# A change to a kernel

A Trainium2 kernel in raw Bass. Each change is traced through the code before it is run; then its result is given, and at the end why.

## The inputs

From the reference program:

~~~python
kernel_name = 'mk_sandwich_d1_jaxref_r8_5503b9'
~~~

The reference program's inputs, by name, type and shape:

~~~text
L0_attn_inputs: float32 [1, 2048, 512]
L0_attn_conv_w: float32 [3, 512, 384]
L0_attn_conv_b: float32 [384]
L0_attn_wq: float32 [128, 16, 64]
L0_attn_bq: float32 [16, 64]
L0_attn_wk: float32 [128, 16, 64]
L0_attn_bk: float32 [16, 64]
L0_attn_wv: float32 [128, 16, 64]
L0_attn_bv: float32 [16, 64]
L0_attn_wo: float32 [16, 64, 128]
L0_attn_bo: float32 [128]
L0_attn_proj_w: float32 [128, 512]
L0_attn_proj_b: float32 [512]
L0_ffn_W: float32 [512, 512]
L0_ffn_b: float32 [512]
L0_ffn_A: float32 [8, 16, 512]
L0_ffn_B: float32 [8, 512, 16]
L0_ffn_router_W: float32 [8, 512]
L0_ffn_router_b: float32 [8]
~~~

## The kernel

This version passes the check below. Parts that the changes do not touch are left out, as marked.

~~~python
from contextlib import ExitStack
import concourse.bass as bass
from concourse import mybir
F32 = mybir.dt.float32
F32R = mybir.dt.float32r
BF16 = mybir.dt.bfloat16
ALU = mybir.AluOpType
ACT = mybir.ActivationFunctionType
AX_X = mybir.AxisListType.X
P = 128
EPS = 1e-5
MASKED = -1e9
# ... lines 13 to 20 left out
):
    _, L, D = x.shape
    C, H, E = wq.shape
    TAPS = conv_w.shape[0]
    NE, R = lora_a.shape[:2]
    KT = D // P
    NBLK = L // P
    GB = 4
    GT = GB * P
    NG = NBLK // GB
    NP = H // 2
    NK = TAPS * KT
# ... lines 33 to 39 left out
    with ExitStack() as ctx:
        def sb(name, shape, dt=F32, scope=ctx):
            return scope.enter_context(nc.sbuf_tensor(name, shape, dt))
        def bank(name):
            return ctx.enter_context(nc.psum_tensor(name, [P, 512], F32))
        def sem(name):
            return ctx.enter_context(nc.semaphore(name))
        x1 = sb("x1", [P, NBLK, D])
# ... lines 48 to 57 stand in the diff
        acc = sb("acc", [P, D])
        ones = sb("ones", [P, P])
        ph1 = ExitStack()
        cw_hi = sb("cw_hi", [P, NK, 3 * C], F32R, ph1)
        cw_lo = sb("cw_lo", [P, NK, 3 * C], F32R, ph1)
# ... lines 63 to 89 left out
        wv_hi, wv_lo = sb("wv_hi", [P, H * E], F32R), sb("wv_lo", [P, H * E], F32R)
        wo_hi, wo_lo = sb("wo_hi", [P, NP, C], F32R), sb("wo_lo", [P, NP, C], F32R)
        pj_hi, pj_lo = sb("pj_hi", [P, D], F32R), sb("pj_lo", [P, D], F32R)
        NB = 3 * NP + 3 + 1
        bias_rows, biases, bq_sc = sb("bias_rows", [NB, P]), sb("biases", [P, NB]), sb("bq_sc", [P, NP])
        bk_sb, bv_sb = biases[:, NP:2 * NP], biases[:, 2 * NP:3 * NP]
        conv_bias, bo_sb = biases[:, 3 * NP:3 * NP + 3], biases[:, 3 * NP + 3:NB]
        pb_sb = sb("pb_sb", [P, D])
        ident16 = sb("ident16", [P, P], BF16)
        mask16 = sb("mask16", [P, 4 * P], BF16)
# ... lines 100 to 110 stand in the diff
        probs = sb("probs", [P, 2, 8, P])
        pT = sb("pT", [P, 8, P])
        ctx_hi, ctx_lo = sb("ctx_hi", [P, 2, GT], F32R), sb("ctx_lo", [P, 2, GT], F32R)
        o_hi, o_lo = sb("o_hi", [P, GT], F32R), sb("o_lo", [P, GT], F32R)
        S_BANK = [bank("scores0"), bank("scores1")]
        Q_BANK, K_BANK = bank("proj_q"), bank("proj_k")
# ... lines 117 to 124 stand in the diff
        out_done = [sem(f"out_done{i}") for i in range(GB)]
        pool_const, dve_const, bias_done = sem("pool_const"), sem("dve_const"), sem("bias_done")
        bias_full = sem("bias_full")
        w_hi_done, w_split = sem("w_hi_done"), sem("w_split")
        edge_zero, edge_step, edge_n, edge_full = sem("edge_zero"), sem("edge_step"), sem("edge_n"), sem("edge_full")
        edge_hi_done, edge_split = sem("edge_hi_done"), sem("edge_split")
        edge_var, edge_rstd = sem("edge_var"), sem("edge_rstd")
        ln1_raw, ln1_stats, ln1_var, ln1_rstd = sem("ln1_raw"), sem("ln1_stats"), sem("ln1_var"), sem("ln1_rstd")
# ... lines 133 to 140 stand in the diff
        pv_full, ctx_hi_done, ctx_split, o_used = sem("pv_full"), sem("ctx_hi_done"), sem("ctx_split"), sem("o_used")
        oacc_full, o_hi_done, o_split, pj_full, pj_evac = sem("oacc_full"), sem("o_hi_done"), sem("o_split"), sem("pj_full"), sem("pj_evac")
        lno_raw, lno_stats, lno_var, lno_rstd = sem("lno_raw"), sem("lno_stats"), sem("lno_var"), sem("lno_rstd")
        on_ready, x1_ready = sem("on_ready"), sem("x1_ready")
        ln2_raw, ln2_stats, ln2_var, ln2_rstd, ln2_kept = sem("ln2_raw"), sem("ln2_stats"), sem("ln2_var"), sem("ln2_rstd"), sem("ln2_kept")
        xm_ready, acc_done = sem("xm_ready"), sem("acc_done")
# ... lines 147 to 152 left out
        y_full, y_ready, y_raw, y_stats, y_var, y_rstd = sem("y_full"), sem("y_ready"), sem("y_raw"), sem("y_stats"), sem("y_var"), sem("y_rstd")
# ... lines 154 to 171 left out
        NW = len(splits)
        def landing(i):
# ... lines 174 to 179 stand in the diff
        block = ctx.enter_context(nc.Block())
# ... lines 181 to 214 left out
        def rsqrt_chain(pool, n, stats_sem, var_sem, done_sem, count, mv, ve, rs, half):
            pool.wait_ge(stats_sem, count)
            nc.gpsimd.tensor_tensor(ve, mv, eps_sb[0:ve.shape[0], 0:n], ALU.add).then_inc(var_sem, 1)
            pool.wait_ge(var_sem, count)
            nc.gpsimd.tensor_tensor(rs, ve, half, ALU.pow).then_inc(done_sem, 1)
        @block.gpsimd
        def _(pool):
            nc.gpsimd.memset(edge[:, :], 0.0).then_inc(edge_zero, 1)
            nc.gpsimd.memset(ident[:, :], 0.0).then_inc(pool_const, 1)
            nc.gpsimd.memset(neg_half[:, :], -0.5).then_inc(pool_const, 1)
            nc.gpsimd.memset(eps_sb[:, :], EPS).then_inc(pool_const, 1)
# ... lines 226 to 241 stand in the diff
                                    pattern=[[0, 4], [-1, P]], channel_multiplier=1).then_inc(pool_const, 1)
            nc.gpsimd.affine_select(out=rowmask[:, 0:1], in_=rowmask[:, 0:1], compare_op=ALU.is_ge, fill=0.0,
                                    base=-Q_START, pattern=[[0, 1]], channel_multiplier=1).then_inc(pool_const, 1)
            nc.gpsimd.affine_select(out=rowmask[:, NBLK - 1:NBLK], in_=rowmask[:, NBLK - 1:NBLK],
                                    compare_op=ALU.is_ge, fill=0.0, base=P - 1 + Q_END, pattern=[[0, 1]],
                                    channel_multiplier=-1).then_inc(pool_const, 1)
            def halo(g, at_edge):
                pool.wait_ge(edge_split, 1)
# ... lines 250 to 259 stand in the diff
                    for h in range(2):
                        pool.wait_ge(rinv_ready, 16 * g + (2 * p + h + 1))
                        part = probs[:, p % 2, 4 * h:4 * h + 4, :]
# ... lines 263 to 288 stand in the diff
            nc.gpsimd.affine_select(out=expert[:, :], in_=expert[:, :], compare_op=ALU.is_ge, fill=0.0, base=0,
# ... lines 290 to 293 left out
            with pool.Fori(0, NBLK // NY) as i:
# ... lines 295 to 303 stand in the diff
        @block.scalar
        def _(act):
            for n, src in enumerate((bq, bk, bv)):
                act.dma_start(bias_rows[n * NP:(n + 1) * NP, :], src.rearrange("(p two) e -> p (two e)", two=2)).then_inc(small_in, 16)
# ... lines 308 to 321 left out
            nc.scalar.activation(edge_hi[:, :, :], V_BANK[:, 0:KT * 2 * NG].rearrange("p (k t) -> p k t", k=KT),
                                 ACT.Copy).then_inc(edge_hi_done, 1)
            act.wait_ge(bias_full, 1)
            nc.scalar.activation(biases[:, :], S_BANK[0][:, 0:NB], ACT.Copy).then_inc(bias_done, 1)
            nc.scalar.activation(bq_sc[:, :], S_BANK[0][:, 0:NP], ACT.Copy, scale=SCALE).then_inc(bias_done, 1)
# ... lines 327 to 385 stand in the diff
            for k in range(KT):
                act.wait_ge(wT_full, k + 1)
                nc.scalar.activation(wT[:, k, :], T_BANK[k % 2][:, :], ACT.Copy).then_inc(wT_ready, 1)
# ... lines 389 to 406 left out
            with act.Fori(0, NBLK // 2) as i:
                n0 = 2 * i
                for s in range(2):
# ... lines 410 to 417 stand in the diff
                dve.wait_ge(raw, count)
            def x_block(n):
# ... lines 420 to 435 stand in the diff
                nc.vector.tensor_tensor(xt_lo[:, :, 1 + b * P:1 + (b + 1) * P], bk[:, :].rearrange("p (k t) -> p k t", k=KT),
                                        xt_hi[:, :, 1 + b * P:1 + (b + 1) * P].bitcast(F32), ALU.subtract).then_inc(xt_split, 1)
# ... lines 438 to 443 left out
            ln1_statistics(0)
            dve.wait_ge(edge_in, 16 * (2 * NG - 2))
# ... lines 446 to 458 stand in the diff
                                    edge_hi[:, :, :].bitcast(F32), ALU.subtract).then_inc(edge_split, 1)
            for i in range(GB, NW):
                split_lo(i)
# ... lines 462 to 479 stand in the diff
                                        op=ALU.max, axis=AX_X, negate=True).then_inc(nmax_ready, 1)
# ... lines 481 to 560 stand in the diff
            def stat(n, c):
                if type(n) is int:
                    return stats2[:, n, c:c + 1]
# ... lines 564 to 595 left out
            def y_statistics(n, s, n_done):
                dve.wait_ge(y_full, n + 1)
                if n_done is not None:
# ... lines 599 to 610 stand in the diff
                for s in range(NY):
# ... lines 612 to 626 left out
        def _(pe):
            def three(bank_ap, lhs_hi, lhs_lo, rhs_hi, rhs_lo, start, stop):
                nc.tensor.matmul(bank_ap, lhs_hi, rhs_hi, start=start, stop=False)
                nc.tensor.matmul(bank_ap, lhs_hi, rhs_lo, start=False, stop=False)
# ... lines 631 to 637 stand in the diff
                pe.wait_ge(xn_ready, b + 1)
                if b >= 2:
                    pe.wait_ge(xt_split, b - 1)
# ... lines 641 to 647 left out
            nc.tensor.transpose(S_BANK[0][:, 0:NB], bias_rows[:, :], ident[0:NB, 0:NB]).then_inc(bias_full, 1)
            pe.wait_ge(bias_done, 2)
# ... lines 650 to 678 stand in the diff
                    if h == 0 and p > 0:
                        pe.wait_ge(ptA_ready, 8 * g + p)
                    if h == 1 and p > 0:
                        pe.wait_ge(ptB_ready, 8 * g + p)
# ... lines 683 to 700 stand in the diff
                if p == 0 and not first:
                    pe.wait_ge(o_split, g)
# ... lines 703 to 753 stand in the diff
            group(NG - 1, False, True)
            pe.wait_ge(ffn_in, 16 * N_FFN)
            for k in range(KT):
                if k >= 2:
                    pe.wait_ge(wT_ready, k - 1)
                for t in range(KT):
                    last = nc.tensor.transpose(T_BANK[k % 2][:, t * P:(t + 1) * P], w_raw[:, t, k * P:(k + 1) * P], ident[:, :])
                last.then_inc(wT_full, 1)
            for t in range(KT):
                last = nc.tensor.transpose(V_BANK[:, t * P:(t + 1) * P], b_raw[:, t, :, :].rearrange("p e r -> p (e r)"), ident[:, :])
            last.then_inc(bT_full, 1)
            for k in range(KT):
                last = nc.tensor.transpose(S_BANK[0][:, k * NE:(k + 1) * NE], r_raw[:, k * P:(k + 1) * P], ident[0:NE, 0:NE])
            last.then_inc(bT_full, 1)
            pe.wait_ge(acc_done, NBLK)
            for k in range(KT):
                last = nc.tensor.matmul(O_BANK[:, k * P:(k + 1) * P], acc[:, k * P:(k + 1) * P], ones[:, :], start=True, stop=True)
# ... lines 771 to 829 left out
~~~

## The check

Each version is built for the chip and then run in the instruction-level simulator with its race detector on. The run must end, and the outputs must be finite and agree with the reference within bounds. A version can fail by a data race, a semaphore race, a deadlock, NaN or inf, wrong values, a read of memory that it has not written, or a refusal by the build. The simulator fills memory that was never written with NaN and refuses most reads of bytes that still belong to an earlier tile.

## Change 1, to the kernel above

~~~diff
--- before.py
+++ after.py
@@ -48,10 +48,12 @@
         rows = sb("rows", [P, GB, D])
         ident = sb("ident", [P, P])
         stats2 = sb("stats2", [P, NBLK, 2])
-        bn_raw = sb("bn_raw", [P, GB, 6])
-        bn_mv = sb("bn_mv", [P, GB, 2])
-        var_eps = sb("var_eps", [P, GB])
-        rstd = sb("rstd", [P, GB])
+        def norm_set(name):
+            return (sb(f"{name}_raw_sb", [P, GB, 6]), sb(f"{name}_mv", [P, GB, 2]), sb(f"{name}_ve", [P, GB]),
+                    sb(f"{name}_rs", [P, GB]))
+        raw_1, mv_1, ve_1, rs_1 = norm_set("in")
+        raw_o, mv_o, ve_o, rs_o = norm_set("attn")
+        raw_2, mv_2, ve_2, rs_2 = norm_set("mid")
         neg_half, eps_sb = sb("neg_half", [P, GB]), sb("eps_sb", [P, GB])
         rowmask = sb("rowmask", [P, NBLK])
         mrstd = sb("mrstd", [P, GB])
@@ -100,11 +102,11 @@
         edge = sb("edge", [2 * NG, D])
         edge_bn, edge_mv = sb("edge_bn", [2 * NG, 6]), sb("edge_mv", [2 * NG, 2])
         edge_hi, edge_lo = sb("edge_hi", [P, KT, 2 * NG], F32R), sb("edge_lo", [P, KT, 2 * NG], F32R)
+        xn = sb("xn", [P, 2, D])
         xt_hi, xt_lo = sb("xt_hi", [P, KT, GT + 2], F32R), sb("xt_lo", [P, KT, GT + 2], F32R)
         qkv_hi, qkv_lo = sb("qkv_hi", [P, 3, GT], F32R), sb("qkv_lo", [P, 3, GT], F32R)
         vh = sb("vh", [P, GB, H * E])
-        q_hi, q_lo = sb("q_hi", [P, GT], F32R), sb("q_lo", [P, GT], F32R)
-        k_hi, k_lo = sb("k_hi", [P, GB, 2, P], F32R), sb("k_lo", [P, GB, 2, P], F32R)
+        qT, kT = sb("qT", [P, 2, GT]), sb("kT", [P, 2, GT])
         nmax = sb("nmax", [P, 2, 8])
         rsum = sb("rsum", [P, 2, 8])
         rinv = sb("rinv", [P, 2, 8])
@@ -117,8 +119,9 @@
         T_BANK = [bank("trans0"), bank("trans1")]
         V_BANK = bank("context")
         O_BANK = bank("attn_out")
-        CONV_BANK = [T_BANK[0], T_BANK[1], V_BANK]
-        PJ_BANK = [Q_BANK, K_BANK]
+        CONV_BANK = [Q_BANK, K_BANK, V_BANK]
+        VH_BANK = [T_BANK[0], T_BANK[1], V_BANK]
+        PJ_BANK = S_BANK
         x_first, x_rest, edge_in, small_in = sem("x_first"), sem("x_rest"), sem("edge_in"), sem("small_in")
         w_in = [sem(f"w_in{i}") for i in range(4)]
         ffn_in = sem("ffn_in")
@@ -133,8 +136,7 @@
         xn_ready, xt_full, xt_hi_done, xt_split = sem("xn_ready"), sem("xt_full"), sem("xt_hi_done"), sem("xt_split")
         halo_done, conv_full, qkv_hi_done, qkv_split = sem("halo_done"), sem("conv_full"), sem("qkv_hi_done"), sem("qkv_split")
         v_full, vh_ready = sem("v_full"), sem("vh_ready")
-        q_full, k_full, q_hi_done, k_hi_done = sem("q_full"), sem("k_full"), sem("q_hi_done"), sem("k_hi_done")
-        q_split, k_split = sem("q_split"), sem("k_split")
+        q_full, k_full, q_ready, k_ready = sem("q_full"), sem("k_full"), sem("q_ready"), sem("k_ready")
         s_full, nmax_ready, exp_done, rinv_ready = sem("s_full"), sem("nmax_ready"), sem("exp_done"), sem("rinv_ready")
         pn_ready, t_full = sem("pn_ready"), sem("t_full")
         ptA_ready, ptB_ready = sem("ptA_ready"), sem("ptB_ready")
@@ -174,6 +176,7 @@
             return vh[:, i % 4, 0:splits[i][2]]
         CH = [2, 0, 1]
         X_SLOTS = [3, 4, 5, 6]
+        QK_AFTER = [1, 5]
         LORA_BANK = [T_BANK[0], T_BANK[1], V_BANK, S_BANK[1]]
         N_SMALL = 6
         N_FFN = KT + 5
@@ -226,16 +229,14 @@
             pool.wait_ge(pool_const, 3)
             nc.gpsimd.affine_select(out=ident[:, :], in_=ident[:, :], compare_op=ALU.not_equal, fill=1.0,
                                     base=0, pattern=[[-1, P]], channel_multiplier=1).then_inc(pool_const, 1)
-            rsqrt_chain(pool, GB, ln1_stats, ln1_var, ln1_rstd, 1, bn_mv[:, :, 1], var_eps[:, :], rstd[:, :], neg_half[:, :])
+            rsqrt_chain(pool, GB, ln1_stats, ln1_var, ln1_rstd, 1, mv_1[:, :, 1], ve_1[:, :], rs_1[:, :], neg_half[:, :])
             rsqrt_chain(pool, 1, edge_n, edge_var, edge_rstd, 1, edge_mv[:, 1:2], edge_bn[:, 0:1], edge_bn[:, 1:2],
                         neg_half[0:2 * NG, 0:1])
             pool.wait_ge(pool_const, 4)
             nc.gpsimd.tensor_copy(ident16[:, :], ident[:, :]).then_inc(pool_const, 1)
             nc.gpsimd.memset(mask16[:, :], 0.0).then_inc(pool_const, 1)
             nc.gpsimd.memset(rowmask[:, :], 1.0).then_inc(pool_const, 1)
-            nc.gpsimd.memset(acc[:, :], 0.0).then_inc(pool_const, 1)
-            nc.gpsimd.memset(ones[:, :], 1.0).then_inc(pool_const, 1)
-            pool.wait_ge(pool_const, 9)
+            pool.wait_ge(pool_const, 7)
             nc.gpsimd.affine_select(out=mask16[:, :].rearrange("p (a k) -> p a k", k=P),
                                     in_=mask16[:, :].rearrange("p (a k) -> p a k", k=P),
                                     compare_op=ALU.is_ge, fill=MASKED, base=0,
@@ -250,10 +251,29 @@
                 for dst, src in ((xt_hi, edge_hi), (xt_lo, edge_lo)):
                     nc.gpsimd.tensor_copy(dst[:, :, 0:GT + 2:GT + 1], src[:, :, at_edge]).then_inc(halo_done, 1)
             halo(0, slice(0, 2))
-            def group(g, last):
-                if not last:
-                    rsqrt_chain(pool, GB, ln1_stats, ln1_var, ln1_rstd, g + 2, bn_mv[:, :, 1], var_eps[:, :],
-                                rstd[:, :], neg_half[:, :])
+            def x1_sums(g1, before):
+                for b in range(GB):
+                    pool.wait_ge(on_ready, before + (b + 1))
+                    xb = x1[:, bass.ds(4 * g1 + b, 1), :].rearrange("p a d -> p (a d)")
+                    nc.gpsimd.tensor_tensor(xb, xb, rows[:, b, :], ALU.add).then_inc(x1_ready, 1)
+            def x1_scales(g1, n):
+                rsqrt_chain(pool, GB, ln2_stats, ln2_var, ln2_rstd, n, mv_2[:, :, 1], ve_2[:, :],
+                            rs_2[:, :], neg_half[:, :])
+                pool.wait_ge(ln2_rstd, n)
+                nc.gpsimd.tensor_tensor(mrstd[:, :], rs_2[:, :], rowmask[:, bass.ds(4 * g1, 4)], ALU.mult).then_inc(ln2_kept, 1)
+                nc.gpsimd.tensor_copy(stats2[:, bass.ds(4 * g1, 4), 0], mv_2[:, :, 0]).then_inc(ln2_kept, 1)
+                nc.gpsimd.tensor_copy(stats2[:, bass.ds(4 * g1, 4), 1], rs_2[:, :]).then_inc(ln2_kept, 1)
+            def row_sums(before):
+                for b in range(GB):
+                    pool.wait_ge(xm_ready, before + (b + 1))
+                    if b > 0:
+                        pool.wait_ge(acc_done, before + b)
+                    nc.gpsimd.tensor_tensor(acc[:, :], acc[:, :], rows[:, b, :], ALU.add).then_inc(acc_done, 1)
+            def attn_scales(n):
+                rsqrt_chain(pool, GB, lno_stats, lno_var, lno_rstd, n, mv_o[:, :, 1], ve_o[:, :],
+                            rs_o[:, :], neg_half[:, :])
+            def group(g, first, last):
+                if not last:
                     pool.wait_ge(conv_full, 3 * g + 3)
                     halo(g + 1, bass.ds(2 * g + 2, 2))
                 for p in range(NP):
@@ -263,26 +283,25 @@
                         nc.gpsimd.tensor_tensor(
                             part, part, rinv[:, p % 2, 4 * h:4 * h + 4].unsqueeze(2).broadcast_to([P, 4, P]),
                             ALU.mult).then_inc(pn_ready, 1)
-                rsqrt_chain(pool, GB, lno_stats, lno_var, lno_rstd, g + 1, bn_mv[:, :, 1], var_eps[:, :],
-                            rstd[:, :], neg_half[:, :])
-                for b in range(GB):
-                    pool.wait_ge(on_ready, 4 * g + (b + 1))
-                    xb = x1[:, bass.ds(4 * g + b, 1), :].rearrange("p a d -> p (a d)")
-                    nc.gpsimd.tensor_tensor(xb, xb, rows[:, b, :], ALU.add).then_inc(x1_ready, 1)
-                rsqrt_chain(pool, GB, ln2_stats, ln2_var, ln2_rstd, g + 1, bn_mv[:, :, 1], var_eps[:, :],
-                            rstd[:, :], neg_half[:, :])
-                pool.wait_ge(ln2_rstd, g + 1)
-                nc.gpsimd.tensor_tensor(mrstd[:, :], rstd[:, :], rowmask[:, bass.ds(4 * g, 4)], ALU.mult).then_inc(ln2_kept, 1)
-                nc.gpsimd.tensor_copy(stats2[:, bass.ds(4 * g, 4), 0], bn_mv[:, :, 0]).then_inc(ln2_kept, 1)
-                nc.gpsimd.tensor_copy(stats2[:, bass.ds(4 * g, 4), 1], rstd[:, :]).then_inc(ln2_kept, 1)
-                for b in range(GB):
-                    pool.wait_ge(xm_ready, 4 * g + (b + 1))
-                    if b > 0:
-                        pool.wait_ge(acc_done, 4 * g + b)
-                    nc.gpsimd.tensor_tensor(acc[:, :], acc[:, :], rows[:, b, :], ALU.add).then_inc(acc_done, 1)
-            with pool.Fori(0, NG - 1) as g:
-                group(g, False)
-            group(NG - 1, True)
+                    if p == 0 and not first:
+                        attn_scales(g)
+                    if p == 1 and not last:
+                        rsqrt_chain(pool, GB, ln1_stats, ln1_var, ln1_rstd, g + 2, mv_1[:, :, 1], ve_1[:, :],
+                                    rs_1[:, :], neg_half[:, :])
+                    if p == 1 and not first:
+                        x1_sums(g - 1, 4 * g - 4)
+                    if p == 3 and not first:
+                        x1_scales(g - 1, g)
+                    if p == 4 and not first:
+                        row_sums(4 * g - 4)
+            group(0, True, False)
+            with pool.Fori(1, NG - 1) as g:
+                group(g, False, False)
+            group(NG - 1, False, True)
+            attn_scales(NG)
+            x1_sums(NG - 1, 4 * NG - 4)
+            x1_scales(NG - 1, NG)
+            row_sums(4 * NG - 4)
             pool.wait_ge(conv_full, 3 * NG)
             nc.gpsimd.memset(expert[:, :], 1.0).then_inc(exp_mark, 1)
             pool.wait_ge(exp_mark, 1)
@@ -295,9 +314,9 @@
                 n0 = NY * i
                 for s in range(NY):
                     pool.wait_ge(y_stats, n0 + (s + 1))
-                    nc.gpsimd.tensor_tensor(var_eps[:, s:s + 1], bn_mv[:, s, 1:2], eps_sb[:, 0:1], ALU.add).then_inc(y_var, 1)
+                    nc.gpsimd.tensor_tensor(ve_o[:, s:s + 1], mv_o[:, s, 1:2], eps_sb[:, 0:1], ALU.add).then_inc(y_var, 1)
                     pool.wait_ge(y_var, n0 + (s + 1))
-                    nc.gpsimd.tensor_tensor(rstd[:, s:s + 1], var_eps[:, s:s + 1], neg_half[:, s:s + 1], ALU.pow).then_inc(y_rstd, 1)
+                    nc.gpsimd.tensor_tensor(rs_o[:, s:s + 1], ve_o[:, s:s + 1], neg_half[:, s:s + 1], ALU.pow).then_inc(y_rstd, 1)
                     pool.wait_ge(yn_ready, n0 + (s + 1))
                     xb = x1[:, bass.ds(n0 + s, 1), :].rearrange("p a d -> p (a d)")
                     nc.gpsimd.tensor_tensor(rows[:, s, :], rows[:, s, :], xb, ALU.add).then_inc(res_ready, 1)
@@ -327,59 +346,58 @@
             for i in range(GB, NW):
                 split_hi(i)
             act.wait_ge(bias_done, 2)
-            def evac_q(g, p):
+            def evac_qk(g, p):
                 act.wait_ge(q_full, 8 * g + (p + 1))
-                nc.scalar.activation(q_hi[:, :], Q_BANK[:, :], ACT.Identity, bias=bq_sc[:, p:p + 1]).then_inc(q_hi_done, 1)
-            def evac_k(g, p):
+                nc.scalar.activation(qT[:, p % 2, :], Q_BANK[:, :], ACT.Identity, bias=bq_sc[:, p:p + 1]).then_inc(q_ready, 1)
                 act.wait_ge(k_full, 8 * g + (p + 1))
-                for h in range(2):
-                    r = slice(E * h, E * h + E)
-                    nc.scalar.activation(k_hi[r, :, h, :], K_BANK[r, :].rearrange("p (b k) -> p b k", b=GB),
-                                         ACT.Identity, bias=bk_sb[r, p:p + 1]).then_inc(k_hi_done, 1)
+                nc.scalar.activation(kT[:, p % 2, :], K_BANK[:, :], ACT.Identity, bias=bk_sb[:, p:p + 1]).then_inc(k_ready, 1)
             def exps(g, p, h):
                 act.wait_ge(nmax_ready, 16 * g + (2 * p + h + 1))
                 if p >= 2:
                     act.wait_ge(t_full, 16 * g + (2 * (p - 2) + h + 1))
-                for j in range(4):
-                    c = 4 * h + j
-                    last = nc.scalar.activation(probs[:, p % 2, c, :], S_BANK[h][:, j * P:(j + 1) * P], ACT.Exp,
+                for b in range(GB):
+                    c = 4 * h + b
+                    last = nc.scalar.activation(probs[:, p % 2, c, :], S_BANK[h][:, b * P:(b + 1) * P], ACT.Exp,
                                                 bias=nmax[:, p % 2, c:c + 1], accum_out=rsum[:, p % 2, c:c + 1])
                 last.then_inc(exp_done, 1)
+            def conv_hi(m, n):
+                act.wait_ge(conv_full, n)
+                nc.scalar.activation(qkv_hi[:, m, :], CONV_BANK[m][:, :], ACT.Identity,
+                                     bias=conv_bias[:, CH[m]:CH[m] + 1]).then_inc(qkv_hi_done, 1)
+            def context_hi(g, p):
+                act.wait_ge(pv_full, 8 * g + (p + 1))
+                if p >= 2:
+                    act.wait_ge(o_used, (NP - 1) * g + (p - 1))
+                nc.scalar.activation(ctx_hi[:, p % 2, :], V_BANK[:, :], ACT.Identity,
+                                     bias=bv_sb[:, p:p + 1]).then_inc(ctx_hi_done, 1)
             def group(g, last):
-                for m in range(3):
-                    act.wait_ge(conv_full, 3 * g + (m + 1))
-                    nc.scalar.activation(qkv_hi[:, m, :], CONV_BANK[m][:, :], ACT.Identity,
-                                         bias=conv_bias[:, CH[m]:CH[m] + 1]).then_inc(qkv_hi_done, 1)
-                evac_q(g, 0)
-                evac_k(g, 0)
                 for u in range(2 * GB):
                     act.wait_ge(v_full, 8 * g + (u + 1))
-                    nc.scalar.activation(vh[:, u // 2, (u % 2) * 512:(u % 2) * 512 + 512], T_BANK[u % 2][:, :],
+                    nc.scalar.activation(vh[:, u // 2, (u % 2) * 512:(u % 2) * 512 + 512], VH_BANK[u % 3][:, :],
                                          ACT.Copy).then_inc(vh_ready, 1)
-                for p in range(NP + 1):
-                    if p < NP:
-                        exps(g, p, 0)
-                    if p + 1 < NP:
-                        evac_q(g, p + 1)
+                    if u in QK_AFTER:
+                        evac_qk(g, QK_AFTER.index(u))
+                for p in range(NP):
+                    exps(g, p, 0)
+                    exps(g, p, 1)
+                    if p + 2 < NP:
+                        evac_qk(g, p + 2)
                     if p >= 1:
-                        act.wait_ge(t_full, 16 * g + 2 * p)
-                        nc.scalar.activation(pT[:, 4:8, :], T_BANK[1][:, :].rearrange("p (a k) -> p a k", a=4),
-                                             ACT.Copy).then_inc(ptB_ready, 1)
-                    if p + 1 < NP:
-                        evac_k(g, p + 1)
-                    if p < NP:
-                        exps(g, p, 1)
-                    if p >= 1:
-                        act.wait_ge(pv_full, 8 * g + p)
-                        if p >= 3:
-                            act.wait_ge(o_used, (NP - 1) * g + (p - 2))
-                        nc.scalar.activation(ctx_hi[:, (p - 1) % 2, :], V_BANK[:, :], ACT.Identity,
-                                             bias=bv_sb[:, p - 1:p]).then_inc(ctx_hi_done, 1)
+                        context_hi(g, p - 1)
                     if not last and p in X_SLOTS:
                         b = X_SLOTS.index(p)
                         xt_hi_part(4 * g + (GB + b + 1), b, T_BANK[0])
+                if not last:
+                    conv_hi(0, 3 * g + 4)
+                context_hi(g, NP - 1)
+                if not last:
+                    conv_hi(1, 3 * g + 5)
                 act.wait_ge(oacc_full, g + 1)
                 nc.scalar.activation(o_hi[:, :], O_BANK[:, :], ACT.Identity, bias=bo_sb[:, 0:1]).then_inc(o_hi_done, 1)
+                if not last:
+                    conv_hi(2, 3 * g + 6)
+            for m in range(3):
+                conv_hi(m, m + 1)
             with act.Fori(0, NG - 1) as g:
                 group(g, False)
             group(NG - 1, True)
@@ -410,8 +428,8 @@
                     x2_hi(n0 + (s + 1), s)
         @block.vector
         def _(dve):
-            nc.vector.memset(k_hi[:, :, :, :].bitcast(F32), 0.0).then_inc(dve_const, 1)
-            nc.vector.memset(k_lo[:, :, :, :].bitcast(F32), 0.0).then_inc(dve_const, 1)
+            nc.vector.memset(acc[:, :], 0.0).then_inc(dve_const, 1)
+            nc.vector.memset(ones[:, :], 1.0).then_inc(dve_const, 1)
             def raw_waited(raw, count):
                 count = count if type(count) is int else dve.to_reg(count)
                 dve.wait_ge(dve_const, 2)
@@ -420,16 +438,20 @@
                 if type(n) is int:
                     return x1[:, n, :]
                 return x1[:, bass.ds(n, 1), :].rearrange("p a d -> p (a d)")
+            def aggregate(raw, mv, raw_sem, count, done):
+                raw_waited(raw_sem, count)
+                for b in range(GB):
+                    last = nc.vector.bn_aggr(mv[:, b, :], raw[:, b, :])
+                last.then_inc(done, 1)
             def ln1_statistics(gg):
                 for b in range(GB):
-                    nc.vector.bn_stats(bn_raw[:, b, :], x_block(4 * gg + b)).then_inc(ln1_raw, 1)
-                raw_waited(ln1_raw, 4 * gg + GB)
-                for b in range(GB):
-                    last = nc.vector.bn_aggr(bn_mv[:, b, :], bn_raw[:, b, :])
-                last.then_inc(ln1_stats, 1)
-            def normed(gg, b):
+                    nc.vector.bn_stats(raw_1[:, b, :], x_block(4 * gg + b)).then_inc(ln1_raw, 1)
+                aggregate(raw_1, mv_1, ln1_raw, 4 * gg + GB, ln1_stats)
+            def normed(gg, b, n_free):
                 dve.wait_ge(ln1_rstd, gg + 1)
-                nc.vector.tensor_scalar(rows[:, b, :], x_block(4 * gg + b), bn_mv[:, b, 0:1], rstd[:, b:b + 1],
+                if n_free is not None:
+                    dve.wait_ge(xt_full, n_free)
+                nc.vector.tensor_scalar(xn[:, b % 2, :], x_block(4 * gg + b), mv_1[:, b, 0:1], rs_1[:, b:b + 1],
                                         ALU.subtract, ALU.mult).then_inc(xn_ready, 1)
             def xt_lo_part(n, b, bk):
                 dve.wait_ge(xt_hi_done, n)
@@ -446,13 +468,15 @@
             nc.vector.bn_stats(edge_bn[:, :], edge[:, :]).then_inc(edge_step, 1)
             dve.wait_ge(edge_step, 1)
             nc.vector.bn_aggr(edge_mv[:, :], edge_bn[:, :]).then_inc(edge_n, 1)
-            for b in range(GB):
-                normed(0, b)
+            for b in range(2):
+                normed(0, b, None)
             dve.wait_ge(edge_rstd, 1)
             nc.vector.tensor_scalar(edge[:, :], edge[:, :], edge_mv[:, 0:1], edge_bn[:, 1:2],
                                     ALU.subtract, ALU.mult).then_inc(edge_step, 1)
             for b in range(GB):
                 xt_lo_part(b + 1, b, T_BANK[b % 2])
+                if b < 2:
+                    normed(0, b + 2, b + 1)
                 split_lo(b)
             dve.wait_ge(edge_hi_done, 1)
             nc.vector.tensor_tensor(edge_lo[:, :, :], V_BANK[:, 0:KT * 2 * NG].rearrange("p (k t) -> p k t", k=KT),
@@ -462,18 +486,11 @@
             dve.wait_ge(small_in, 16 * N_SMALL)
             dve.wait_ge(bias_done, 2)
             dve.wait_ge(x_rest, 16 * (NG - 1))
-            def lo_q(g, p):
-                dve.wait_ge(q_hi_done, 8 * g + (p + 1))
-                nc.vector.scalar_tensor_tensor(out=q_lo[:, :], in0=Q_BANK[:, :], scalar=bq_sc[:, p:p + 1],
-                                               in1=q_hi[:, :].bitcast(F32), op0=ALU.add, op1=ALU.subtract).then_inc(q_split, 1)
-            def lo_k(g, p):
-                for h in range(2):
-                    r = slice(E * h, E * h + E)
-                    dve.wait_ge(k_hi_done, 16 * g + (2 * p + h + 1))
-                    nc.vector.scalar_tensor_tensor(
-                        out=k_lo[r, :, h, :], in0=K_BANK[r, :].rearrange("p (b k) -> p b k", b=GB),
-                        scalar=bk_sb[r, p:p + 1], in1=k_hi[r, :, h, :].bitcast(F32),
-                        op0=ALU.add, op1=ALU.subtract).then_inc(k_split, 1)
+            def conv_lo(m, n):
+                dve.wait_ge(qkv_hi_done, n)
+                nc.vector.scalar_tensor_tensor(
+                    out=qkv_lo[:, m, :], in0=CONV_BANK[m][:, :], scalar=conv_bias[:, CH[m]:CH[m] + 1],
+                    in1=qkv_hi[:, m, :].bitcast(F32), op0=ALU.add, op1=ALU.subtract).then_inc(qkv_split, 1)
             def row_max(g, p, h):
                 dve.wait_ge(s_full, 16 * g + (2 * p + h + 1))
                 nc.vector.tensor_reduce(nmax[:, p % 2, 4 * h:4 * h + 4], S_BANK[h][:, :].rearrange("p (a k) -> p a k", a=4),
@@ -481,80 +498,95 @@
             def row_inv(g, p, h):
                 dve.wait_ge(exp_done, 16 * g + (2 * p + h + 1))
                 nc.vector.reciprocal(rinv[:, p % 2, 4 * h:4 * h + 4], rsum[:, p % 2, 4 * h:4 * h + 4]).then_inc(rinv_ready, 1)
-            def group(g, first, last):
-                for m in range(3):
-                    dve.wait_ge(qkv_hi_done, 3 * g + (m + 1))
-                    nc.vector.scalar_tensor_tensor(
-                        out=qkv_lo[:, m, :], in0=CONV_BANK[m][:, :], scalar=conv_bias[:, CH[m]:CH[m] + 1],
-                        in1=qkv_hi[:, m, :].bitcast(F32), op0=ALU.add, op1=ALU.subtract).then_inc(qkv_split, 1)
-                lo_q(g, 0)
-                lo_k(g, 0)
-                if not first and not last:
-                    dve.wait_ge(ln2_kept, 3 * g)
-                    dve.wait_ge(acc_done, 4 * g)
-                if not last:
-                    ln1_statistics(g + 1)
-                for p in range(NP + 1):
-                    if p < NP:
-                        row_max(g, p, 0)
-                    if 1 <= p:
-                        row_inv(g, p - 1, 1)
-                    if p >= 2:
-                        ctx_lo_part(g, p - 2)
-                    if p < NP:
-                        row_max(g, p, 1)
-                    if p >= 1:
-                        dve.wait_ge(t_full, 16 * g + (2 * p - 1))
-                        nc.vector.tensor_copy(pT[:, 0:4, :], T_BANK[0][:, :].rearrange("p (a k) -> p a k", a=4)).then_inc(ptA_ready, 1)
-                    if p + 1 < NP:
-                        lo_q(g, p + 1)
-                    if p < NP:
-                        row_inv(g, p, 0)
-                    if p + 1 < NP:
-                        lo_k(g, p + 1)
-                    if not last and p + 1 in X_SLOTS:
-                        normed(g + 1, X_SLOTS.index(p + 1))
-                    if not last and p in X_SLOTS:
-                        b = X_SLOTS.index(p)
-                        xt_lo_part(4 * g + (GB + b + 1), b, T_BANK[0])
-                ctx_lo_part(g, NP - 1)
-                dve.wait_ge(o_hi_done, g + 1)
-                nc.vector.scalar_tensor_tensor(out=o_lo[:, :], in0=O_BANK[:, :], scalar=bo_sb[:, 0:1],
-                                               in1=o_hi[:, :].bitcast(F32), op0=ALU.add, op1=ALU.subtract).then_inc(o_split, 1)
-                for b in range(GB):
-                    dve.wait_ge(pj_full, 4 * g + (b + 1))
-                    nc.vector.tensor_tensor(rows[:, b, :], PJ_BANK[b % 2][:, :], pb_sb[:, :], ALU.add).then_inc(pj_evac, 1)
-                for b in range(GB):
-                    dve.wait_ge(pj_evac, 4 * g + (b + 1))
-                    nc.vector.bn_stats(bn_raw[:, b, :], rows[:, b, :]).then_inc(lno_raw, 1)
-                raw_waited(lno_raw, 4 * g + GB)
-                for b in range(GB):
-                    done = nc.vector.bn_aggr(bn_mv[:, b, :], bn_raw[:, b, :])
-                done.then_inc(lno_stats, 1)
-                dve.wait_ge(lno_rstd, g + 1)
-                for b in range(GB):
-                    nc.vector.tensor_scalar(rows[:, b, :], rows[:, b, :], bn_mv[:, b, 0:1], rstd[:, b:b + 1],
-                                            ALU.subtract, ALU.mult).then_inc(on_ready, 1)
-                for b in range(GB):
-                    dve.wait_ge(x1_ready, 4 * g + (b + 1))
-                    nc.vector.bn_stats(bn_raw[:, b, :], x_block(4 * g + b)).then_inc(ln2_raw, 1)
-                raw_waited(ln2_raw, 4 * g + GB)
-                for b in range(GB):
-                    done = nc.vector.bn_aggr(bn_mv[:, b, :], bn_raw[:, b, :])
-                done.then_inc(ln2_stats, 1)
-                dve.wait_ge(ln2_kept, 3 * g + 1)
-                for b in range(GB):
-                    nc.vector.tensor_scalar(rows[:, b, :], x_block(4 * g + b), bn_mv[:, b, 0:1], mrstd[:, b:b + 1],
-                                            ALU.subtract, ALU.mult).then_inc(xm_ready, 1)
-            def ctx_lo_part(g, p):
+            def probs_back(g, p, h):
+                dve.wait_ge(t_full, 16 * g + (2 * p + h + 1))
+                nc.vector.tensor_copy(pT[:, 4 * h:4 * h + 4, :], T_BANK[h][:, :].rearrange("p (a k) -> p a k", a=4)
+                                      ).then_inc(ptA_ready if h == 0 else ptB_ready, 1)
+            def context_lo(g, p):
                 dve.wait_ge(ctx_hi_done, 8 * g + (p + 1))
                 nc.vector.scalar_tensor_tensor(out=ctx_lo[:, p % 2, :], in0=V_BANK[:, :], scalar=bv_sb[:, p:p + 1],
                                                in1=ctx_hi[:, p % 2, :].bitcast(F32), op0=ALU.add,
                                                op1=ALU.subtract).then_inc(ctx_split, 1)
+            def attn_statistics(n):
+                for b in range(GB):
+                    nc.vector.bn_stats(raw_o[:, b, :], rows[:, b, :]).then_inc(lno_raw, 1)
+                aggregate(raw_o, mv_o, lno_raw, 4 * n, lno_stats)
+            def attn_norm(n):
+                dve.wait_ge(lno_rstd, n)
+                for b in range(GB):
+                    nc.vector.tensor_scalar(rows[:, b, :], rows[:, b, :], mv_o[:, b, 0:1], rs_o[:, b:b + 1],
+                                            ALU.subtract, ALU.mult).then_inc(on_ready, 1)
+            def x1_statistics(n, before):
+                for b in range(GB):
+                    dve.wait_ge(x1_ready, before + (b + 1))
+                    nc.vector.bn_stats(raw_2[:, b, :], x_block(before + b)).then_inc(ln2_raw, 1)
+                aggregate(raw_2, mv_2, ln2_raw, 4 * n, ln2_stats)
+            def x1_averaged(n, before):
+                dve.wait_ge(ln2_kept, 3 * n)
+                for b in range(GB):
+                    nc.vector.tensor_scalar(rows[:, b, :], x_block(before + b), mv_2[:, b, 0:1], mrstd[:, b:b + 1],
+                                            ALU.subtract, ALU.mult).then_inc(xm_ready, 1)
+            def group(g, first, last):
+                for p in range(NP):
+                    if p >= 1:
+                        row_inv(g, p - 1, 1)
+                    if p >= 2:
+                        context_lo(g, p - 2)
+                    row_max(g, p, 0)
+                    row_max(g, p, 1)
+                    if p >= 1:
+                        probs_back(g, p - 1, 0)
+                        probs_back(g, p - 1, 1)
+                    row_inv(g, p, 0)
+                    if p == 0 and not first:
+                        attn_statistics(g)
+                    if p == 1 and not first:
+                        attn_norm(g)
+                    if p == 1 and not last:
+                        ln1_statistics(g + 1)
+                    if p == 3 and not first:
+                        x1_statistics(g, 4 * g - 4)
+                    if p == 4 and not first:
+                        x1_averaged(g, 4 * g - 4)
+                    if not last and p + 1 in X_SLOTS:
+                        b = X_SLOTS.index(p + 1)
+                        normed(g + 1, b, 4 * g + (b + 3))
+                    if not last and p in X_SLOTS:
+                        b = X_SLOTS.index(p)
+                        xt_lo_part(4 * g + (GB + b + 1), b, T_BANK[0])
+                row_inv(g, NP - 1, 1)
+                context_lo(g, NP - 2)
+                if not last:
+                    conv_lo(0, 3 * g + 4)
+                probs_back(g, NP - 1, 0)
+                probs_back(g, NP - 1, 1)
+                context_lo(g, NP - 1)
+                if not last:
+                    conv_lo(1, 3 * g + 5)
+                dve.wait_ge(o_hi_done, g + 1)
+                nc.vector.scalar_tensor_tensor(out=o_lo[:, :], in0=O_BANK[:, :], scalar=bo_sb[:, 0:1],
+                                               in1=o_hi[:, :].bitcast(F32), op0=ALU.add, op1=ALU.subtract).then_inc(o_split, 1)
+                if not last:
+                    conv_lo(2, 3 * g + 6)
+                if not first:
+                    dve.wait_ge(acc_done, 4 * g)
+                for b in range(GB):
+                    dve.wait_ge(pj_full, 4 * g + (b + 1))
+                    nc.vector.tensor_tensor(rows[:, b, :], PJ_BANK[b % 2][:, :], pb_sb[:, :], ALU.add).then_inc(pj_evac, 1)
+                if last:
+                    dve.wait_ge(pj_evac, 4 * NG)
+                else:
+                    dve.wait_ge(pj_evac, 4 * g + GB)
+            for m in range(3):
+                conv_lo(m, m + 1)
             group(0, True, False)
             with dve.Fori(1, NG - 1) as g:
                 group(g, False, False)
             group(NG - 1, False, True)
+            attn_statistics(NG)
+            attn_norm(NG)
+            x1_statistics(NG, 4 * NG - 4)
+            x1_averaged(NG, 4 * NG - 4)
             def x2_norm(n, s):
                 nc.vector.tensor_scalar(x2n[:, s, :], x_block(n), stat(n, 0), stat(n, 1),
                                         ALU.subtract, ALU.mult).then_inc(x2_ready, 1)
@@ -599,12 +631,12 @@
                     dve.wait_ge(out_done[s], n_done)
                 nc.vector.tensor_tensor(rows[:, s, :], Y_BANK[s % 2][:, :], y_bias[:, :], ALU.add).then_inc(y_ready, 1)
                 dve.wait_ge(y_ready, n + 1)
-                nc.vector.bn_stats(bn_raw[:, s, :], rows[:, s, :]).then_inc(y_raw, 1)
+                nc.vector.bn_stats(raw_o[:, s, :], rows[:, s, :]).then_inc(y_raw, 1)
                 raw_waited(y_raw, n + 1)
-                nc.vector.bn_aggr(bn_mv[:, s, :], bn_raw[:, s, :]).then_inc(y_stats, 1)
+                nc.vector.bn_aggr(mv_o[:, s, :], raw_o[:, s, :]).then_inc(y_stats, 1)
             def y_norm(n, s):
                 dve.wait_ge(y_rstd, n + 1)
-                nc.vector.tensor_scalar(rows[:, s, :], rows[:, s, :], bn_mv[:, s, 0:1], rstd[:, s:s + 1],
+                nc.vector.tensor_scalar(rows[:, s, :], rows[:, s, :], mv_o[:, s, 0:1], rs_o[:, s:s + 1],
                                         ALU.subtract, ALU.mult).then_inc(yn_ready, 1)
             x2_lo(1, 0)
             def ffn_rows(n0, rounds, first, last):
@@ -631,7 +663,7 @@
                 return nc.tensor.matmul(bank_ap, lhs_lo, rhs_hi, start=False, stop=stop)
             def x_transposes(bk, b):
                 for k in range(KT):
-                    last = nc.tensor.transpose(bk[:, k * P:(k + 1) * P], rows[:, b, k * P:(k + 1) * P], ident[:, :])
+                    last = nc.tensor.transpose(bk[:, k * P:(k + 1) * P], xn[:, b % 2, k * P:(k + 1) * P], ident[:, :])
                 last.then_inc(xt_full, 1)
             pe.wait_ge(pool_const, 4)
             for b in range(GB):
@@ -650,29 +682,45 @@
             pe.wait_ge(w_split, NH)
             pe.wait_ge(edge_split, 1)
             pe.wait_ge(dve_const, 2)
-            pe.wait_ge(pool_const, 12)
-            def project_qk(g, p, w_wait):
-                if w_wait:
-                    pe.wait_ge(w_split, w_wait)
-                if p > 0:
-                    pe.wait_ge(q_split, 8 * g + p)
-                    pe.wait_ge(k_split, 16 * g + 2 * p)
+            pe.wait_ge(pool_const, 10)
+            def convolve(m, gg, before):
+                if m == 0:
+                    pe.wait_ge(xt_split, 4 * gg + GB)
+                    pe.wait_ge(halo_done, 2 * gg + 2)
+                if before is not None:
+                    pe.wait_ge((q_ready, k_ready, ctx_split)[m], 8 * before)
+                for k in range(NK):
+                    c = slice(CH[m] * P, (CH[m] + 1) * P)
+                    t = slice(k // KT, k // KT + GT)
+                    done = three(CONV_BANK[m][:, :], cw_hi[:, k, c], cw_lo[:, k, c], xt_hi[:, k % KT, t],
+                                 xt_lo[:, k % KT, t], k == 0, k == NK - 1)
+                done.then_inc(conv_full, 1)
+            def project_qk(g, p):
+                if p == 0:
+                    pe.wait_ge(qkv_split, 3 * g + 3)
+                else:
+                    pe.wait_ge(q_ready, 8 * g + p)
+                    pe.wait_ge(k_ready, 8 * g + p)
                 c = slice(p * P, (p + 1) * P)
                 three(Q_BANK[:, :], wq_hi[:, c], wq_lo[:, c], qkv_hi[:, 1, :], qkv_lo[:, 1, :], True, True).then_inc(q_full, 1)
                 three(K_BANK[:, :], wk_hi[:, c], wk_lo[:, c], qkv_hi[:, 2, :], qkv_lo[:, 2, :], True, True).then_inc(k_full, 1)
             def scores(g, p, first):
-                pe.wait_ge(q_split, 8 * g + (p + 1))
-                pe.wait_ge(k_split, 16 * g + (2 * p + 2))
+                pe.wait_ge(q_ready, 8 * g + (p + 1))
+                pe.wait_ge(k_ready, 8 * g + (p + 1))
+                if p > 0:
+                    pe.wait_ge(exp_done, 16 * g + 2 * p)
+                elif not first:
+                    pe.wait_ge(pj_evac, 4 * g)
                 for h in range(2):
-                    if p > 0 or not first:
-                        pe.wait_ge(exp_done, 16 * g + (2 * p + h - 1 if p > 0 else 0))
                     nc.tensor.matmul(S_BANK[h][:, :], ident16[:, :], mask16[:, :], start=True, stop=False)
-                    for b in range(2 * h, 2 * h + 2):
-                        t = slice(b * P, (b + 1) * P)
-                        last = three(S_BANK[h][:, (b % 2) * 256:(b % 2) * 256 + 256], q_hi[:, t], q_lo[:, t],
-                                     k_hi[:, b, :, :].rearrange("p h k -> p (h k)"),
-                                     k_lo[:, b, :, :].rearrange("p h k -> p (h k)"), False, b % 2 == 1)
-                    last.then_inc(s_full, 1)
+                for b in range(GB):
+                    t = slice(b * P, (b + 1) * P)
+                    for h in range(2):
+                        r = slice(E * h, E * h + E)
+                        done = nc.tensor.matmul(S_BANK[h][:, t], qT[r, p % 2, t], kT[r, p % 2, t],
+                                                start=False, stop=b == GB - 1)
+                        if b == GB - 1:
+                            done.then_inc(s_full, 1)
             def transpose_probs(g, p):
                 for h in range(2):
                     pe.wait_ge(pn_ready, 16 * g + (2 * p + h + 1))
@@ -683,18 +731,16 @@
                     for j in range(4):
                         last = nc.tensor.transpose(T_BANK[h][:, j * P:(j + 1) * P], probs[:, p % 2, 4 * h + j, :], ident[:, :])
                     last.then_inc(t_full, 1)
-            def context(g, p, first):
-                if p > 0 or not first:
+            def context(g, p):
+                if p > 0:
                     pe.wait_ge(ctx_split, 8 * g + p)
-                for b in range(GB):
-                    if b == 0:
-                        pe.wait_ge(ptA_ready, 8 * g + (p + 1))
-                    if b == 2:
-                        pe.wait_ge(ptB_ready, 8 * g + (p + 1))
+                pe.wait_ge(ptA_ready, 8 * g + (p + 1))
+                pe.wait_ge(ptB_ready, 8 * g + (p + 1))
+                for b in range(GB):
                     for h in range(2):
                         last = nc.tensor.matmul(V_BANK[E * h:E * h + E, b * P:(b + 1) * P],
                                                 vh[:, b, (2 * p + h) * E:(2 * p + h + 1) * E],
-                                                pT[:, 2 * b + h, :], start=True, stop=True)
+                                                pT[:, 4 * h + b, :], start=True, stop=True)
                 last.then_inc(pv_full, 1)
             def project_out(g, p, first):
                 pe.wait_ge(ctx_split, 8 * g + (p + 1))
@@ -703,51 +749,61 @@
                 last = three(O_BANK[:, :], wo_hi[:, p, :], wo_lo[:, p, :], ctx_hi[:, p % 2, :], ctx_lo[:, p % 2, :],
                              p == 0, p == NP - 1)
                 last.then_inc(o_used if p < NP - 1 else oacc_full, 1)
+            def values(g, u, first):
+                if u == 0:
+                    pe.wait_ge(qkv_split, 3 * g + 3)
+                    if not first:
+                        pe.wait_ge(ptA_ready, 8 * g)
+                        pe.wait_ge(ptB_ready, 8 * g)
+                if u >= 3:
+                    pe.wait_ge(vh_ready, 8 * g + (u - 2))
+                t = slice((u // 2) * P, (u // 2 + 1) * P)
+                c = slice((u % 2) * 512, (u % 2) * 512 + 512)
+                three(VH_BANK[u % 3][:, :], qkv_hi[:, 0, t], qkv_lo[:, 0, t], wv_hi[:, c], wv_lo[:, c],
+                      True, True).then_inc(v_full, 1)
             def group(g, first, last):
-                pe.wait_ge(xt_split, 4 * g + GB)
-                pe.wait_ge(halo_done, 2 * g + 2)
-                for m in range(3):
-                    for k in range(NK):
-                        c = slice(CH[m] * P, (CH[m] + 1) * P)
-                        t = slice(k // KT, k // KT + GT)
-                        done = three(CONV_BANK[m][:, :], cw_hi[:, k, c], cw_lo[:, k, c], xt_hi[:, k % KT, t],
-                                     xt_lo[:, k % KT, t], k == 0, k == NK - 1)
-                    done.then_inc(conv_full, 1)
-                pe.wait_ge(qkv_split, 3 * g + 3)
-                if not first:
-                    pe.wait_ge(pj_evac, 4 * g)
-                project_qk(g, 0, NW)
                 for u in range(2 * GB):
-                    if u >= 2:
-                        pe.wait_ge(vh_ready, 8 * g + (u - 1))
-                    t = slice((u // 2) * P, (u // 2 + 1) * P)
-                    c = slice((u % 2) * 512, (u % 2) * 512 + 512)
-                    three(T_BANK[u % 2][:, :], qkv_hi[:, 0, t], qkv_lo[:, 0, t], wv_hi[:, c], wv_lo[:, c],
-                          True, True).then_inc(v_full, 1)
-                for p in range(NP + 2):
-                    if p < NP:
-                        scores(g, p, first)
-                    if p + 1 < NP:
-                        project_qk(g, p + 1, 0)
+                    values(g, u, first)
+                    if u in QK_AFTER:
+                        project_qk(g, QK_AFTER.index(u))
+                for p in range(NP):
+                    scores(g, p, first)
                     if p == 1:
                         pe.wait_ge(vh_ready, 8 * g + 8)
                     if not last and p - 1 in X_SLOTS:
                         pe.wait_ge(xt_split, 4 * g + (GB + X_SLOTS.index(p - 1) + 1))
-                    if 1 <= p <= NP:
+                    if p >= 1:
                         transpose_probs(g, p - 1)
-                        context(g, p - 1, first)
+                    if p + 2 < NP:
+                        project_qk(g, p + 2)
+                    if p >= 1:
+                        context(g, p - 1)
                     if p >= 2:
                         project_out(g, p - 2, first)
                     if not last and p in X_SLOTS:
                         b = X_SLOTS.index(p)
                         pe.wait_ge(xn_ready, 4 * g + (GB + b + 1))
                         x_transposes(T_BANK[0], b)
+                if not last:
+                    convolve(0, g + 1, g + 1)
+                transpose_probs(g, NP - 1)
+                project_out(g, NP - 2, first)
+                context(g, NP - 1)
+                if not last:
+                    convolve(1, g + 1, g + 1)
+                project_out(g, NP - 1, first)
+                if not last:
+                    convolve(2, g + 1, g + 1)
+                pe.wait_ge(exp_done, 16 * g + 16)
                 pe.wait_ge(o_split, g + 1)
                 for b in range(GB):
                     if b >= 2:
                         pe.wait_ge(pj_evac, 4 * g + (b - 1))
                     t = slice(b * P, (b + 1) * P)
                     three(PJ_BANK[b % 2][:, :], o_hi[:, t], o_lo[:, t], pj_hi[:, :], pj_lo[:, :], True, True).then_inc(pj_full, 1)
+            for m in range(3):
+                convolve(m, 0, None)
+            pe.wait_ge(w_split, NW)
             group(0, True, False)
             with pe.Fori(1, NG - 1) as g:
                 group(g, False, False)
~~~

### Trace

1. The diff, in order.
   - SBUF: `bn_*`, `var_eps` and `rstd` become three sets (`in`, `attn`, `mid`). `xn`, `qT`, `kT` replace `q_hi/lo` and `k_hi/lo`.
   - Banks: `CONV_BANK` = Q, K, V; `VH_BANK` = T0, T1, V; `PJ_BANK = S_BANK`.
   - Semaphores: `q_ready`, `k_ready` replace the split pairs. `QK_AFTER` is new.
   - Pool: the `acc` and `ones` memsets leave, and tail work of group g-1 moves into group g.
   - ACT: `evac_qk`, `conv_hi` and `context_hi`; next-group convolution evacuated in the tail.
   - DVE: `acc` and `ones` memsets, deferred norms, `conv_lo`, `probs_back`.
   - PE: `convolve` hoisted, fp32 scores per head, `pT` index `4 * h + b`, `values`, projection through `PJ_BANK`.
   - FFN: `raw_o`, `mv_o`, `ve_o`, `rs_o`.

2. Space. With D = 512, `q_*` and `k_*` release 4 + 8 = 12 KiB; `xn` takes 4 KiB and `qT`, `kT` take 8 KiB. The norm sets add 320 bytes. Growth is negligible, and PSUM stays at eight banks.

3. Constants. Pool now reaches 4 + 3 = 7 increments before the affine selects and 10 after them, matching waits 7 and 10. `acc` is written on DVE. Pool reads it after `xm_ready`, which DVE raises after its own `dve_const` wait of 2; PE waits `dve_const` 2 for `ones`. Closed.

4. `values`. Does u reuse a bank early? u = 3 waits `vh_ready` 8g+1, the evacuation of u = 0; u = 7 waits 8g+5, that of u = 4. In later groups u = 0 waits ptA/ptB 8g for T0/T1, and `qkv_split` 3g+3 covers the convolution result in V. Closed.

5. `project_qk`. p = 0 follows `qkv_split` 3g+3, so the convolution in Q and K has been read by ACT and DVE. p = 1 waits `q_ready` 8g+1, raised by ACT after its u = 1. ACT's evacuation after u = 5 needs the second projection, which PE issues after u = 5. `qT[p % 2]` is rewritten for p+2 after `q_full`, later on PE than scores p. The Trainium skill's TensorE page states that matmuls complete in program order. Closed.

6. Scores and context. The mask matmul starts each bank and head h accumulates into columns `b * P`. `probs` column 4h+b goes to `pT` 4h+b, and context reads that with head 2p+h of `vh[:, b]`. The layouts agree.

7. Slots, p = 3 to 6. `normed(g+1, 0)` waits `xt_full` 4g+3, the reader of the previous b = 2, so `xn[0]` is free. b = 2 waits 4g+5, raised by PE at p = 3, while DVE asks at p = 4. T0 is free for x transposes because `context` waited ptA; the next probs transpose waits `xt_split`. No cycle.

8. Deferred norms, g = 1. DVE p = 0 raises `lno_stats` 1; Pool's `attn_scales(1)` follows probs 0, whose second half needs `row_inv(1, 0, 1)` at the start of DVE p = 1. DVE then waits `lno_rstd` 1. Pool p = 1 needs the `row_inv` at DVE p = 2, which nothing blocks. `x1_statistics` at p = 3 waits `x1_ready` 1 to 4, `ln2_kept` reaches 3 before `x1_averaged` at p = 4, and `acc_done` 4 guards `rows` before evacuation. For g = NG-1 the same formulas give 4NG-4 and onward, and the epilogue uses NG. Closed.

9. Hoisted convolution. `convolve(0, g+1, g+1)` waits `xt_split` 4g+8, `halo_done` 2g+4 and `q_ready` 8g+8; m = 1 waits `k_ready` 8g+8; m = 2 waits `ctx_split` 8g+8. The matching context work precedes it on PE, ACT and DVE. `qkv_hi` is overwritten only after PE passed every project and value read. Closed.

10. Projection in `S_BANK`. Entry waits `exp_done` 16g+16, so the score readers are done. b = 0 writes S0, b = 1 S1, b = 2 S0 after `pj_evac` 4g+1, b = 3 S1 after `pj_evac` 4g+2. The next group's `scores` waits `pj_evac` 4g. That closes every group with a successor.

11. Who closes the last group? After `group(NG - 1, False, True)` PE issues `pe.wait_ge(ffn_in, 16 * N_FFN)`, transposes into `T_BANK` with `wT_ready` waits 1 and 2, transposes into `V_BANK`, and then `nc.tensor.transpose(S_BANK[0][:, k * NE:(k + 1) * NE], r_raw...)`. The reader in question is DVE's evacuation of b = 2, `nc.vector.tensor_tensor(rows[:, b, :], PJ_BANK[b % 2][:, :], ...)`, which raises `pj_evac` to 4NG-1. PE's highest wait on that semaphore is 4(NG-1)+2 = 4NG-2, which covers only b = 1. The wait for `acc_done` NBLK comes after the S0 transposes.

12. Can another semaphore carry the order? `wT_ready` comes from ACT, whose stream after the last group goes from `o_hi` straight to `wT_full`; `o_hi` needs `oacc_full`, which precedes all projections. ACT never waits for DVE's `pj_evac`. DVE's `wait_ge(pj_evac, 4 * NG)` holds only DVE. `ffn_in` comes from DMAs whose gating lines are left out. The printed Pool code guards its first FFN tile by `conv_full` 3NG, which is reached before the last group and so gives no order after b = 2. Nothing printed orders the S0 transposes after the DVE read.

13. Did the old layout need that wait? Projection then used Q and K, and the S0 transposes followed the last exp reads through `pn_ready`. Moving `PJ_BANK` onto `S_BANK` creates the obligation. T0/T1 are covered by ptA/ptB 8NG, and V by `ctx_split` 8NG, so only S0 is exposed. The PSUM page of the Trainium skill says a TensorE write and a VectorE read of one bank and quadrant need a semaphore between them. The intervening transposes give DVE time, but time is not an order.

14. Weighing. Loop counts, operand forms and space close, and no cycle appears. The unordered pair is the TensorE write to `S_BANK[0]` for `r_raw` against DVE's read of the last group's third projection, present on every run unless the unseen `ffn_in` gate waits for late DVE work. The forecast is a reported data race on that bank.

Verdict before the run: it fails with a data race (chance of passing: 24 in 100).

### Result

The version failed with a data race.

~~~text
PsumBankConflict: PSUM bank conflict (core 0): PE WRITE(scores0) and the earlier DVE READ(scores0) both use PSUM bank 0, partitions 0-31, and nothing orders them: the earlier instruction is DVE instruction #408 and engine PE is only synchronized with DVE instructions through #407.
Prior Instruction I-1821 : DVE TensorTensor wait:S[pj_full]>=15 out=[dt.float32@rows_set+1024:[[2048, 128], [1, 512]]] in=[dt.float32@scores0_set:[[512, 128], [1, 512]], dt.float32@pb_sb_set:[[512, 128], [1, 512]]] op=AluOpType.add  update:S[pj_evac]++1
Current Instruction I-3972 :  PE Matmult out=[dt.float32@scores0_set:[[512, 128], [1, 8]]] in=[dt.float32@ident_set:[[128, 8], [1, 8]], dt.float32@r_raw_set:[[512, 8], [1, 128]]] start_tensor_calc=True stop_tensor_calc=True is_transpose=True tile_size=(32, 128) tile_position=(0, 0) 
~~~

## Trying a fix

Step 11 found this: with NG = 4, DVE #408, waiting `pj_full` 15, reads `scores0`, while PE knows DVE only through #407, whose `pj_evac` is 14. The `r_raw` transpose needs a wait; count 4 * NG covers `S_BANK[1]` too.

~~~diff
--- before.py
+++ after.py
@@ -819,4 +819,5 @@
                 last = nc.tensor.transpose(V_BANK[:, t * P:(t + 1) * P], b_raw[:, t, :, :].rearrange("p e r -> p (e r)"), ident[:, :])
             last.then_inc(bT_full, 1)
+            pe.wait_ge(pj_evac, 4 * NG)
             for k in range(KT):
                 last = nc.tensor.transpose(S_BANK[0][:, k * NE:(k + 1) * NE], r_raw[:, k * P:(k + 1) * P], ident[0:NE, 0:NE])
~~~

DVE raises `pj_evac` to 4 * NG after its last projection read, and those reads need only projections PE has already issued, so the new wait adds no cycle. It orders both score banks before their reuse. The other banks are covered by `q_ready`, `k_ready`, `ctx_split`, `o_split` and the `ptA_ready`/`ptB_ready` pair. What remains is a second fault in the feed-forward part, much of which is left out. Chance of passing: 87 in 100.

The patched version passed the check.

The run confirms that the missing order was the fault and that no second fault follows in this check; it was not run on a chip. The patch cures the fault and keeps the whole change. DVE's last evacuations do not need the projections only: they also follow its wait for `acc_done` 4 * NG - 4. Pool raises that count inside the last group without any PE work after the new wait, so the wait still adds no cycle. For `S_BANK[0]` a count of 4 * NG - 1 would do, so the wait also holds PE for the b = 3 evacuation and gives up that overlap. The wait could also stand right after the last `group` call.

## Why change 1 failed

The deciding rule comes from the Trainium skill's PSUM page: software must order a TensorE write after a VectorE read of the same bank and quadrant. By that page, an overlap on a chip raises `PSUM_COLLISION`, and the colliding read mostly gets wrong data. The missing order is therefore a real hazard there, though how often the two would meet was not measured. Before the change the projection stood in Q and K, so the score banks carried no such read.

The trace in hindsight. The forecast was right, with the right cause. Step 11 decided it, and step 13 correctly explains why the old Q/K projection did not need the wait.

Step 8 is false in "For g = NG-1 the same formulas give 4NG-4 and onward". The offset `4 * g - 4` is then 4NG-8 = 8, so the `x1_ready` waits are 9 to 12; 4NG-4 = 12 is the epilogue's offset. The closure itself survives.

Step 12 left the `ffn_in` gate open, because its lines are left out. The message settles that no such gate ordered the read.

To carry over. When a change moves a PSUM use onto another bank inside a group loop, check the bank's first use by another engine after the last group. The next group's wait that protects the reuse is missing there, and the last waits inside the group may cover only the earlier evacuations.
